# A change to a kernel

A Trainium2 kernel in Tile. Each change is traced through the code before it is run; then its result is given, and at the end why.

## The inputs

The reference program's inputs, by name, type and shape:

~~~text
x: float32 [4, 32, 128, 128]
L0_conv_norm1_w: float32 [1]
L0_conv_norm1_b: float32 [1]
L0_conv_Kcw: float32 [1, 32, 32, 17, 2]
L0_conv_Ksw: float32 [32, 1]
L0_conv_Qcw: float32 [1, 32, 32, 17, 2]
L0_conv_Qsw: float32 [32, 1]
L0_conv_Vcw: float32 [1, 32, 32, 17, 2]
L0_conv_Vsw: float32 [32, 1]
L0_conv_Pcw: float32 [32, 1, 64, 33, 2]
L0_conv_Psw: float32 [1, 32]
L0_conv_attn_w: float32 [1]
L0_conv_attn_b: float32 [1]
L0_conv_norm2_w: float32 [1]
L0_conv_norm2_b: float32 [1]
L0_conv_m0cw: float32 [1, 1, 64, 33, 2]
L0_conv_m0sw: float32 [1, 1]
L0_conv_m1cw: float32 [1, 1, 64, 33, 2]
L0_conv_m1sw: float32 [1, 1]
L0_conv_mon_w: float32 [1]
L0_conv_mon_b: float32 [1]
L1_attn_W1: float32 [256, 16]
L1_attn_b1: float32 [16]
L1_attn_w2: float32 [16, 1]
L1_attn_b2: float32 [1]
L1_ffn_router_w: float32 [128, 8]
L1_ffn_router_b: float32 [8]
L1_ffn_expert_w: float32 [8, 128, 128]
L1_ffn_expert_b: float32 [8, 128]
~~~

## The kernel

This version passes the check below. Parts that the changes do not touch are left out, as marked.

~~~python
import numpy as np
import concourse.bass as bass
import concourse.tile as tile
from concourse import mybir
from concourse.masks import make_identity
F32 = mybir.dt.float32
AF = mybir.ActivationFunctionType
ALU = mybir.AluOpType
AX = mybir.AxisListType
PSUM = bass.MemoryType.PSUM
P = 128
B, T, H, C = 4, 32, 128, 128
NH = 32
KX, KY = 64, 33
# ... lines 15 to 20 left out
NE = 8
IC = 1024
NB = IC // P
QC = 512
QB = QC // P
(N1W, N1B, AW, AB, N2W, N2B, MW, MB, S0, S1, B2) = range(11)
B1, W2, RB = 11, 27, 43
NSMALL = 51
def _constants():
    w = np.arange(P)
    kx = np.concatenate([np.arange(32), np.arange(-32, 0)])
# ... lines 32 to 62 left out
NK = 13
# ... lines 64 to 75 left out
def _inv_std(nc, small, out, var, eps, nhalf):
    n = out.shape[1]
    ve = small.tile([P, n], F32, name="ve", tag=f"ve{n}")
    nc.vector.tensor_scalar(ve, var, eps, None, ALU.add)
    nc.gpsimd.tensor_tensor(out, ve, nhalf.to_broadcast([P, n]), ALU.pow)
def layer0(
    tc, x, kcw, qcw, vcw, pcw, m0cw, m1cw, mcol0, heads, small_row, by_p, inv_cols, dram, x1
):
    nc = tc.nc
    pools = [tc.tile_pool(name="l0_const", bufs=1), tc.tile_pool(name="l0_ps", bufs=2, space=PSUM)]
    pools.append(tc.tile_pool(name="l0_x", bufs=2))
    const, ps, images = (p.__enter__() for p in pools)
    def load(b):
        xt = images.tile([P, T, C], F32, name=f"x_{b}", tag="x")
# ... lines 90 to 98 left out
    at = [0]
# ... lines 100 to 107 left out
    par = const.tile([P, NSMALL], F32, name="par")
    nc.sync.dma_start(out=par, in_=small_row.partition_broadcast(P))
    ident = const.tile([P, P], F32, name="ident")
# ... lines 111 to 119 left out
    for n, src in enumerate((m0cw, m1cw)):
# ... lines 121 to 138 left out
        nc.vector.tensor_tensor(h[:, 1:2], w[:, 1, 0:1], m[:, 1:2], ALU.subtract)
        nc.vector.tensor_scalar(h, h, 0.5, None, ALU.mult)
        cr = const.tile([P, KY], F32, name=f"cross{n}")
# ... lines 142 to 149 left out
        energy.append(en)
        cross.append(cr)
    w_re = const.tile([P, KA, NH], F32, name="w_re")
    w_im = const.tile([P, KA, NH], F32, name="w_im")
    qk = const.tile([NH, NH], F32, name="qk")
    gb = const.tile([P, 2, 2, NM], F32, name="gb")
    hs = const.tile([NH, 4], F32, name="hs")
    nc.scalar.dma_start(out=hs, in_=heads)
    ks, qs, vs, psw = (hs[:, i : i + 1] for i in range(4))
    pv = const.tile([2 * NH, 1], F32, name="pv")
    nc.scalar.dma_start(out=pv[:NH], in_=heads[:, 2:3])
    nc.scalar.dma_start(out=pv[NH:], in_=heads[:, 2:3])
    psw2 = const.tile([2 * NH, 1], F32, name="psw2")
# ... lines 163 to 165 left out
    with tc.tile_pool(name="l0_prep", bufs=1) as prep:
        def padded(src, name):
            raw = prep.tile([NH, 32, KA, 2], F32, name=f"{name}_raw")
            nc.sync.dma_start(out=raw, in_=src)
            out = []
            for ri in range(2):
                t = prep.tile([NH, KX, KA], F32, name=f"{name}_{ri}")
# ... lines 173 to 175 left out
                c0 = prep.tile([NH, KX], F32, name=f"{name}_c0_{ri}")
                nc.vector.tensor_copy(c0, t[:, :, 0])
                op = ALU.add if ri == 0 else ALU.subtract
                nc.vector.tensor_tensor(t[:, 1:, 0], c0[:, 1:], c0[:, :0:-1], op)
# ... lines 180 to 182 left out
                out.append(t)
# ... lines 184 to 187 left out
        nc.vector.tensor_scalar(k_re, k_re, ks, None, ALU.add)
        nc.vector.tensor_scalar(q_re, q_re, qs, None, ALU.add)
# ... lines 190 to 192 left out
        for part, (a, b, c, d, op) in enumerate(
            (
                (q_re, k_re, q_im, k_im, ALU.add),
                (q_im, k_re, q_re, k_im, ALU.subtract),
            )
        ):
# ... lines 199 to 205 left out
            dst = (w_re, w_im)[part]
            for y0 in range(0, KA, 16):
                n = min(16, KA - y0)
                pt = ps.tile([P, 16, NH], F32, name="pt", tag="a")
                for y in range(n):
                    nc.tensor.transpose(
                        pt[:, y, :],
                        wd[:, y0 + y].rearrange("n h x -> n (h x)"),
                        ident[:NH, :NH],
                    )
                nc.vector.tensor_copy(dst[:, y0 : y0 + n], pt[:, :n])
        nc.vector.memset(w_re[96:97, 0], 0.0)
        qk1 = prep.tile([NH, 1], F32, name="qk1")
        nc.vector.tensor_scalar(qk1, qs, ks, 128.0, ALU.mult, ALU.mult)
        qkd = prep.tile([NH, NH], F32, name="qkd")
        nc.vector.tensor_scalar(qkd, ident[:NH, :NH], qk1, None, ALU.mult)
# ... lines 222 to 226 left out
        pw = prep.tile([NH, KX, KY, 2], F32, name="pw")
        nc.sync.dma_start(out=pw, in_=pcw)
        p1 = prep.tile([NH, KX, KA], F32, name="p1")
        nc.vector.tensor_scalar(p1, pw[:, :, :KA, 0], psw, None, ALU.add)
        gd = dram.tile([2, NH, NM], F32, name="gd")
        for ri, (b, d, op) in enumerate(
            ((v_re, v_im, ALU.subtract), (v_im, v_re, ALU.add))
        ):
            g = prep.tile([NH, KX, KY], F32, name=f"g{ri}")
            nc.vector.tensor_scalar(g, pw[:, :, :, ri], vs, None, ALU.mult)
            nc.vector.tensor_mul(t1, p1, b)
            nc.vector.tensor_mul(t2, pw[:, :, :KA, 1], d)
# ... lines 239 to 247 left out
    work = [
        tc.tile_pool(name="l0_big", bufs=1),
        tc.tile_pool(name="l0_grp", bufs=2),
        tc.tile_pool(name="l0_small", bufs=1),
    ]
    big, grp, small = (p.__enter__() for p in work)
    pools += work
# ... lines 255 to 261 left out
    def per_image(name):
        return small.tile([P, T], F32, name=name, tag=name)
    def scalars(op, name, a, b):
        out = per_image(name)
        if isinstance(b, float) or b.shape[1] == 1:
# ... lines 267 to 270 left out
    def inv_std(name, var, n=T):
        ve, r, t = (one(f"{name}{k}", n) for k in ("_ve", "", "_t"))
        nc.vector.tensor_scalar(ve, var, 1e-5, None, ALU.add)
        nc.scalar.activation(r, ve, AF.Ln)
        nc.scalar.activation(r, r, AF.Exp, scale=-0.5)
# ... lines 276 to 280 left out
    def stats(name, st):
        pk = small.tile([P, 2, T], F32, name="pk", tag="pk")
        sq = small.tile([P, T, 2], F32, name="pk_sq", tag="pk_sq")
        nc.vector.tensor_tensor(pk[:, 0], st[:, :, 1], st[:, :, 4], ALU.add)
        nc.vector.tensor_tensor(pk[:, 1], st[:, :, 2], st[:, :, 5], ALU.add)
        nc.vector.tensor_mul(sq, st[:, :, 1::3], st[:, :, 1::3])
        nc.vector.scalar_tensor_tensor(
            pk[:, 1], pk[:, 1], 1.0 / 64, sq[:, :, 0], ALU.mult, ALU.add
        )
        nc.vector.tensor_tensor(pk[:, 1], pk[:, 1], sq[:, :, 1], ALU.add)
        m = ps.tile([P, 2, T], F32, name="m", tag="wide")
        nc.tensor.matmul(m, mean_w, pk, start=True, stop=True)
        mean, var = per_image(f"{name}_mean"), per_image(f"{name}_var")
        nc.vector.tensor_copy(mean, m[:, 0])
        nc.vector.tensor_mul(var, mean, mean)
        nc.vector.tensor_tensor(var, m[:, 1], var, ALU.subtract)
        return mean, var
    def forward(images, c1, c2, take, change=None):
        n = c1.shape[1]
        z = grp.tile([P, GI, 192], F32, name="z", tag="z")
        for k in range(0, GI, 2):
            pz = ps.tile([P, 2, 192], F32, name="pz", tag="a")
            for j in range(2):
                nc.tensor.matmul(pz[:, j], images[k + j], rows, start=True, stop=True)
            evacuate(z[:, k : k + 2], pz)
        if change is not None:
            change(z)
        for k in range(0, GI, 4):
            px = ps.tile([P, 4, n], F32, name="px", tag="b")
            for j in range(4):
                nc.tensor.matmul(px[:, j], z[:, k + j, :P], c1, start=True, stop=False)
                nc.tensor.matmul(px[:, j], z[:, k + j, 64:], c2, start=False, stop=True)
            take(k, px)
    def inverse(spec, take):
        for k in range(0, GI, 4):
# ... lines 316 to 318 left out
            v = grp.tile([2 * KY, 4, P], F32, name="v", tag="v", bufs=3)
            evacuate(v, pv2)
            four = ps.tile([P, 4, C], F32, name="four", tag="b")
# ... lines 322 to 328 left out
    def sums(name, matrix, src):
        m = ps.tile(list(src.shape), F32, name=name, tag="wide")
        nc.tensor.matmul(m, matrix, src, start=True, stop=True)
        return m
    def one(name, n=1):
        return small.tile([P, n], F32, name=name, tag=name)
    def image_sums(b, xt):
        rows8 = ps.tile([64, 4, C], F32, name="rows8", tag="wide")
        for g in GROUPS:
            xx2 = grp.tile([P, GI, C], F32, name="xx2", tag="pr", bufs=6)
            nc.scalar.activation(xx2, xt[:, g : g + GI], AF.Square)
            for h in range(2):
                m = g // 4 + h
                for k, src in enumerate((xt[:, 4 * m : 4 * m + 4], xx2[:, 4 * h : 4 * h + 4])):
                    nc.tensor.matmul(
                        rows8[32 * k : 32 * k + 32],
                        one_of_8[:, 7 - m : 39 - m],
                        src,
# ... lines 347 to 349 left out
        ev = grp.tile([64, 4, C], F32, name="ev", tag="v", bufs=3)
        nc.scalar.copy(ev, rows8)
        s12 = ps.tile([P, 2, 512], F32, name="s12", tag="wide")[:, :, :T]
        for j in range(4):
            for k in range(2):
                r = slice(32 * k, 32 * k + 8)
                nc.tensor.matmul(s12[:, k, j::4], ev[r, j], ident[r, r], start=True, stop=True)
        sv = small.tile([P, 2, T], F32, name="sv", tag="sv")
        nc.vector.tensor_copy(sv, s12)
        tot = one("tot", 2)
        nc.vector.tensor_reduce(tot, sv, AX.X, ALU.add)
        mg = sums("mg", group, tot)
        gm = one("gm")
        nc.vector.tensor_copy(gm, mg[:, 0:1])
        gv = one("gv")
        nc.vector.tensor_mul(gv, gm, gm)
        nc.vector.tensor_tensor(gv, mg[:, 1:2], gv, ALU.subtract)
        gr, _ = inv_std("gn_r", gv, 1)
        gs = one("gs")
        nc.vector.tensor_mul(gs, gm, gr)
        both = small.tile([P, 2, 32], F32, name="both", tag="both")
        nc.vector.tensor_scalar(both[:, 0], of_group, gr, None, ALU.mult)
        nc.vector.tensor_scalar(both[:, 1], of_group, gs, -1.0, ALU.mult, ALU.mult)
        by_group = small.tile([P, 2, 32], F32, name="by_group", tag="by_group")
        nc.vector.tensor_copy(by_group, sums("bg", ones, both))
        n = 1 + 2 * KY
        colg = small.tile([P, 2, n], F32, name="colg", tag="colg")
        nc.vector.tensor_scalar(colg[:, 0], cols1[:, :n], gr, None, ALU.mult)
        nc.vector.tensor_scalar(colg[:, 1], cols2[:, :n], gr, None, ALU.mult)
        m128 = one("m128")
        nc.vector.tensor_scalar(m128, gm, 128.0, None, ALU.mult)
        gs128 = one("gs128")
        nc.vector.tensor_scalar(gs128, gs, 128.0, None, ALU.mult)
        gg = one("gg")
        nc.vector.tensor_mul(gg, gs, gs128)
        gr2 = one("gr2")
        nc.vector.tensor_mul(gr2, gr, gr)
        grs = one("grs")
        nc.vector.tensor_scalar(grs, gs, gr, -2.0, ALU.mult, ALU.mult)
        y12 = small.tile([P, 2, T], F32, name="y12", tag="y12")
        nc.vector.tensor_scalar(y12[:, 0], sv[:, 0], gr, gs128, ALU.mult, ALU.subtract)
# ... lines 391 to 395 left out
        my = sums("my", ones, y12)
# ... lines 397 to 399 left out
        nc.vector.tensor_tensor(yv, my[:, 1], yv, ALU.subtract)
        yr, _ = inv_std("n1_r", yv)
        ysc = scalars(ALU.mult, "n1_s", yr, par[:, N1W : N1W + 1])
        return by_group, colg, m128, ysc
    normed = image_sums(0, loaded)
    for b in range(B):
        xt = loaded
# ... lines 407 to 411 left out
        for g in GROUPS:
            def scaled(k, px):
                i = slice(g + k, g + k + 4)
                nc.vector.tensor_tensor(
                    xx[:, i], px, ysc[:, i].unsqueeze(2).to_broadcast([P, 4, n]), ALU.mult
                )
            def less_mean(z):
                nc.vector.tensor_scalar(z[:, :, 0], z[:, :, 0], m128, None, ALU.subtract)
                nc.vector.tensor_scalar(z[:, :, P], z[:, :, P], m128, None, ALU.add)
            forward([xt[:, g + t] for t in range(GI)], colg[:, 0], colg[:, 1], scaled, less_mean)
# ... lines 422 to 425 left out
        nc.vector.tensor_copy(xf_of(0)[0:1], par[0:1, N1B : N1B + 1].to_broadcast([1, T]))
        nc.vector.tensor_copy(xi_of(0)[64:65], par[64:65, N1B : N1B + 1].to_broadcast([1, T]))
# ... lines 428 to 432 left out
        for part in range(2):
            nc.sync.dma_start(
                out=xd[:, part].rearrange("t x y -> x t y"),
                in_=xx[64 * part : 64 * part + 64, :, 1 + KY :],
# ... lines 437 to 439 left out
        for k, y0 in enumerate((1 + KY, 1)):
# ... lines 441 to 452 left out
        sod = grp.tile([T, T, T], F32, name="sod", tag="pr", bufs=6)
        nc.vector.tensor_tensor(
            sod,
            ident[:T, :T].unsqueeze(2).to_broadcast([T, T, T]),
            so.unsqueeze(1).to_broadcast([T, T, T]),
# ... lines 458 to 460 left out
        for yy in range(KA):
            xs_p = xp[:, yy].unsqueeze(2).to_broadcast(tt)
            xs_s = xm[:, yy].unsqueeze(2).to_broadcast(tt)
            pa = grp.tile(tt, F32, name="pa", tag="pr", bufs=6)
            pb = grp.tile(tt, F32, name="pb", tag="pr", bufs=6)
            for k, t in enumerate((pa, pb)):
                other = xm[:, k * KA + yy].unsqueeze(1).to_broadcast(tt)
# ... lines 468 to 471 left out
            for j, (wt, pp, h) in enumerate(
                (w, p, h) for w, p in ((w_re, pa), (w_im, pb)) for h in range(2)
            ):
                nc.tensor.matmul(
                    sp[32 * j : 32 * j + 32],
                    wt[:, yy],
# ... lines 478 to 481 left out
        spt = grp.tile([P, T, 16], F32, name="spt", tag="v", bufs=3)
# ... lines 483 to 500 left out
        ph = grp.tile(nn, F32, name="ph", tag="pr", bufs=6)
        mx = small.tile([2 * NH, 16], F32, name="mx", tag="mx")
        nc.vector.tensor_reduce(mx, sc.rearrange("n s t -> n t s"), AX.X, ALU.max)
        nc.vector.tensor_tensor(ph, sc, mx.unsqueeze(1).to_broadcast(nn), ALU.subtract)
        nc.scalar.activation(ph, ph, AF.Exp)
        sm = small.tile([2 * NH, 16], F32, name="sm", tag="mx")
        nc.vector.tensor_reduce(sm, ph.rearrange("n s t -> n t s"), AX.X, ALU.add)
        nc.vector.reciprocal(sm, sm)
        nc.vector.tensor_tensor(ph, ph, sm.unsqueeze(1).to_broadcast(nn), ALU.mult)
# ... lines 510 to 525 left out
        for h in range(2):
            r = slice(32 * h, 32 * h + 32)
            cm = ps.tile([P, T, 16], F32, name="cm", tag="a")
            nc.tensor.matmul(cm, pv[r].to_broadcast([NH, P]), ph[r], start=True, stop=True)
            cd = grp.tile([P, T, 16], F32, name="cd", tag="v", bufs=3)
            nc.vector.tensor_tensor(cd, cm, sel.unsqueeze(2).to_broadcast([P, T, 16]), ALU.mult)
            nc.vector.tensor_reduce(
                cp[:, 16 * h : 16 * h + 16], cd.rearrange("p s t -> p t s"), AX.X, ALU.add
            )
        nc.vector.tensor_add(cp, cp, same)
        bd = small.tile([P, 4, T], F32, name="bd", tag="bd")
        nc.vector.tensor_tensor(
            bd,
            block.unsqueeze(2).to_broadcast([P, 4, T]),
            cp.unsqueeze(1).to_broadcast([P, 4, T]),
            ALU.mult,
        )
        q = big.tile([P, T, C], F32, name=f"q_{b}", tag="q")
        def skips(c0):
            px = ps.tile([P, 4, P], F32, name="pxt", tag="a")
            for k in range(4):
                for j in range(4):
                    nc.tensor.matmul(
                        px[32 * j : 32 * j + 32, k],
                        xt[:, :, c0 + 4 * k + j],
                        ident,
# ... lines 552 to 554 left out
            xq = grp.tile([P, 4, P], F32, name="xq", tag="v", bufs=3)
            for k in range(4):
                g = c0 // 4 + k
                nc.scalar.activation(
                    xq[:, k],
                    px[:, k],
                    AF.Identity,
                    bias=by_group[:, 1, g : g + 1],
                    scale=by_group[:, 0, g : g + 1],
# ... lines 564 to 569 left out
            nc.scalar.copy(q[:, :, c0 : c0 + 16], sk.rearrange("w c t -> w t c"))
        rs = big.tile([P, KX, KY], F32, name=f"rs_{b}", tag="rs")
        at_c = 0
        for x0 in range(0, KX, NK):
            nk = min(NK, KX - x0)
            m = nk * KY
            po = ps.tile([P, NK * KY], F32, name="po", tag="a")[:, :m]
            for i in range(4):
                xb = grp.tile([P, 2, NK * KY], F32, name="xb", tag="xb", bufs=4)[:, :, :m]
                for r in range(2):
                    nc.sync.dma_start(
# ... lines 581 to 583 left out
                        .unsqueeze(1)
                        .to_broadcast([8, 16, m]),
# ... lines 586 to 589 left out
                for k in range(2):
                    for ri in range(2):
                        u = grp.tile([P, 2, NK * KY], F32, name="u", tag="pr", bufs=6)[:, :, :m]
                        gk = gb[:, k, ri, x0 * KY : x0 * KY + m].unsqueeze(1).to_broadcast([P, 2, m])
# ... lines 594 to 597 left out
                        for r in range(2):
                            j = 2 * ri + r
                            nc.tensor.matmul(
                                po[32 * j : 32 * j + 32],
# ... lines 602 to 606 left out
                if i % 2 and at_c < C:
                    skips(at_c)
                    at_c += 16
            nc.scalar.copy(rs[:, x0 : x0 + nk].rearrange("p x y -> p (x y)"), po)
        yf = big.tile([P, T, 2, KY], F32, name=f"yf_{b}", tag="spec")
        for y0 in range(0, KY, 8):
            n = min(8, KY - y0)
            py = ps.tile([P, 8, 2, T], F32, name="py", tag="b")
            for k in range(n):
                for part in range(2):
                    nc.tensor.matmul(
                        py[64 * part : 64 * part + 64, k],
                        rs[:, :, y0 + k],
                        comb[:, 32 * part : 32 * part + 64],
# ... lines 621 to 625 left out
        for g in GROUPS:
            def add_p(k, four):
                i = slice(g + k, g + k + 4)
# ... lines 629 to 632 left out
        qm, qv = stats("q", st)
        qr, _ = inv_std("q_r", qv)
        ra = scalars(ALU.mult, "ra", qr, par[:, AW : AW + 1])
        va = scalars(ALU.mult, "va", ra, ra)
        nc.vector.tensor_mul(va, va, qv)
        r2, _ = inv_std("r2", va)
        nc.vector.tensor_mul(r2, r2, ra)
        nc.vector.tensor_scalar(r2, r2, par[:, N2W : N2W + 1], None, ALU.mult)
        xr = xt
# ... lines 642 to 646 left out
        def spectra(layer, src):
# ... lines 648 to 650 left out
            shape = [P, 4, 2, KY]
            def over_modes(ri):
                return w[:, ri].unsqueeze(1).unsqueeze(1).to_broadcast(shape)
            def halves(t):
                return t.rearrange("p t (r y) -> p t r y", r=2)
            for g in GROUPS:
                def weighted(k, px):
                    i = slice(g + k, g + k + 4)
                    part = grp.tile([P, 4, 2 * KY], F32, name="part", tag="part", bufs=3)
                    nc.scalar.activation(sq[:, i], px[:, :, KY : 2 * KY], AF.Square)
                    nc.vector.tensor_tensor(
                        halves(spec[:, i]), halves(px[:, :, KY:]), over_modes(0), ALU.mult
                    )
                    nc.vector.tensor_tensor(
                        halves(part), halves(px[:, :, : 2 * KY]), over_modes(1), ALU.mult
                    )
                    nc.gpsimd.tensor_tensor(spec[:, i], spec[:, i], part, ALU.add)
                forward([src[:, g + t] for t in range(GI)], cols1[:, 1:], cols2[:, 1:], weighted)
            nc.vector.memset(spec[0:1, :, 0], 0.0)
            return spec, sq
        def weighed(name, sq, weights):
            t = big.tile([P, T, KY], F32, name="wsq", tag="xx")
            nc.vector.tensor_tensor(
                t, sq, weights.unsqueeze(1).to_broadcast([P, T, KY]), ALU.mult
            )
            s = per_image(f"{name}_s")
            nc.vector.tensor_reduce(s, t, AX.X, ALU.add)
# ... lines 678 to 686 left out
        r0, ve = inv_std("r0", v0)
        hq = scalars(ALU.mult, "hq", ve, r0)
        nc.vector.tensor_scalar(hq, hq, par[:, S0 : S0 + 1], None, ALU.mult)
        hs0 = scalars(ALU.mult, "hs0", r0, r2)
        hb = scalars(ALU.mult, "hb", r2, qm)
        nc.vector.tensor_scalar(hb, hb, -1.0, par[:, N2B : N2B + 1], ALU.mult, ALU.add)
        nc.vector.tensor_scalar(hb, hb, par[:, S0 : S0 + 1], None, ALU.mult)
        gl = big.tile([P, T, C], F32, name=f"g_{b}", tag="y")
        st = grp.tile([P, T, 6], F32, name="st", tag="st")
        for g in GROUPS:
            def gelu(k, four):
                for j in range(4):
# ... lines 699 to 702 left out
                    nc.scalar.activation(
# ... lines 704 to 706 left out
                        bias=hb[:, t : t + 1],
                        scale=hs0[:, t : t + 1],
# ... lines 709 to 715 left out
        glm, glv = stats("gl", st)
# ... lines 717 to 719 left out
        r1, _ = inv_std("r1", v1)
        s1 = par[:, S1 : S1 + 1]
# ... lines 722 to 728 left out
        rm, _ = inv_std("rm", v1)
        nc.vector.tensor_scalar(rm, rm, par[:, MW : MW + 1], None, ALU.mult)
        c3 = scalars(ALU.mult, "c3", rm, r1)
        c2 = scalars(ALU.mult, "c2", rm, s1)
        cq = scalars(ALU.mult, "cq", ra, qm)
        cg = scalars(ALU.mult, "cg", c2, glm)
        nc.vector.tensor_tensor(cq, cq, cg, ALU.add)
        nc.vector.tensor_scalar(cq, cq, -1.0, par[:, AB : AB + 1], ALU.mult, ALU.add)
        nc.vector.tensor_scalar(cq, cq, par[:, MB : MB + 1], None, ALU.add)
        for g in GROUPS:
            i = slice(g, g + GI)
            for t in range(g, g + GI):
                nc.scalar.activation(
                    gl[:, t],
                    gl[:, t],
                    AF.Identity,
                    bias=cq[:, t : t + 1],
                    scale=c2[:, t : t + 1],
                )
            nc.gpsimd.tensor_tensor(xr[:, i], xr[:, i], gl[:, i], ALU.add)
            def last(k, four):
                for j in range(4):
                    t = g + k + j
                    nc.vector.scalar_tensor_tensor(
                        xr[:, t], four[:, j], c3[:, t : t + 1], xr[:, t], ALU.mult, ALU.add
                    )
            inverse(spec[:, i], last)
            nc.sync.dma_start(out=x1[b, i].rearrange("t w c -> w t c"), in_=xr[:, i])
    for p in reversed(pools):
        p.__exit__(None, None, None)
def layer1(tc, x1, w1t_in, signs, vec17, expert_w, expert_b, router_w, small_row, out):
    nc = tc.nc
    nblk = T
    pools = [
        tc.tile_pool(name="l1_const", bufs=1),
        tc.tile_pool(name="l1_keys", bufs=2),
        tc.tile_pool(name="l1_work", bufs=2),
        tc.tile_pool(name="l1_small", bufs=2),
        tc.tile_pool(name="l1_ps", bufs=1, space=PSUM),
    ]
    const, keys, work, small, ps = (p.__enter__() for p in pools)
    tc.keep_in_program_order(nc.scalar.preload_act_table_set("natural_log_exp_and_others"))
    ident = const.tile([P, P], F32, name="ident1")
    make_identity(nc, ident)
    par = const.tile([P, NSMALL], F32, name="par1")
    nc.sync.dma_start(out=par, in_=small_row.partition_broadcast(P))
    nhalf = const.tile([P, 1], F32, name="nhalf1")
    nc.vector.memset(nhalf, -0.5)
    wr = const.tile([P, NE], F32, name="wr")
# ... lines 778 to 788 stand in the diff
        in_=later,
# ... lines 790 to 796 stand in the diff
    for e in range(NE):
        nc.vector.memset(rank[:, e : e + 1], float(NE - e))
    centre = const.tile([P, P + 1], F32, name="centre")
    nc.vector.tensor_scalar(centre[:, :P], ident, 1.0 / C, None, ALU.subtract)
# ... lines 801 to 806 stand in the diff
    nc.sync.dma_start(out=w1t, in_=w1t_in)
    v17 = const.tile([A + 1, 2], F32, name="v17")
    nc.sync.dma_start(out=v17, in_=vec17)
    mq, mk = (const.tile([P, P], F32, name=n) for n in ("mq", "mk"))
    for s, dst in ((0, mq), (1, mk)):
        pm = misc("pm")
        nc.tensor.matmul(pm[:, :P], w1t[:, s], sg[:A], start=True, stop=True)
        nc.vector.tensor_copy(dst, pm[:, :P])
    pv = misc("pv")
# ... lines 816 to 847 stand in the diff
            nc.tensor.transpose(pt[:, j * P : (j + 1) * P], src[:, 4 * h + j, :], ident)
# ... lines 849 to 892 stand in the diff
                q = (k0 + k) % QB * P
                nc.tensor.matmul(
                    pa[:, k], att[(k0 + k) // QB][:, q : q + P], centre, start=True, stop=True
                )
            rden = small.tile([P, 2, 1], F32, name="rden", tag="rden")
            nc.vector.tensor_scalar(rden, pa[:, :, C:], 1e-10, None, ALU.add)
            nc.vector.reciprocal(rden, rden)
            for k in range(2):
                nc.vector.scalar_tensor_tensor(
                    xc[:, k0 + k], pa[:, k, :C], rden[:, k], xc[:, k0 + k], ALU.mult, ALU.add
# ... lines 903 to 979 stand in the diff
    def begin(c):
        b, i0 = chunks[c]
        if i0 == 0:
            own = (keys.tile([P, nblk, C], F32, name=f"kx_{b}", tag="kx"),) + tuple(
                keys.tile([P, nblk * P], F32, name=f"{n}_{b}", tag=n) for n in ("ke", "kf")
# ... lines 985 to 1053 stand in the diff
                e = work.tile([P, QC], F32, name="e", tag="e", bufs=5)
                live[v, "e"] = e
# ... lines 1056 to 1098 stand in the diff
    import concourse.bacc as bacc
    from concourse.bass_utils import run_bass_kernel_spmd
    l0 = {k[8:]: np.asarray(v) for k, v in inputs.items() if k.startswith("L0_conv_")}
    l1 = {k[3:]: np.asarray(v) for k, v in inputs.items() if k.startswith("L1_")}
    by_p, inv_cols = _constants()
    row = [l0[k] for k in ("norm1_w", "norm1_b", "attn_w", "attn_b", "norm2_w", "norm2_b")]
    row += [l0["mon_w"], l0["mon_b"], l0["m0sw"], l0["m1sw"], l1["attn_b2"]]
    row += [l1["attn_b1"], l1["attn_w2"], l1["ffn_router_b"]]
    heads = [l0["Ksw"], l0["Qsw"], l0["Vsw"], l0["Psw"].reshape(NH, 1)]
    arrays = {
        "x": np.asarray(inputs["x"]),
        "kcw": l0["Kcw"][0],
        "qcw": l0["Qcw"][0],
        "vcw": l0["Vcw"][0],
        "pcw": l0["Pcw"][:, 0],
        "m0cw": l0["m0cw"][0, 0],
        "m1cw": l0["m1cw"][0, 0],
        "mcol0": np.stack([l0[k][0, 0, -np.arange(KX) % KX, 0] for k in ("m0cw", "m1cw")]),
        "heads": np.concatenate(heads, 1),
        "small_row": np.concatenate([r.reshape(-1) for r in row]),
        "by_p": by_p,
        "inv_cols": inv_cols,
        "w1t": np.transpose(l1["attn_W1"].reshape(2, P, A), (2, 0, 1)),
        "signs": _signs(),
        "vec17": np.stack(
            [
                np.concatenate([l1["attn_b1"].reshape(-1), np.zeros(1, np.float32)]),
                np.concatenate([l1["attn_w2"].reshape(-1), l1["attn_b2"].reshape(-1)]),
            ],
            1,
        ),
        "expert_w": l1["ffn_expert_w"],
        "expert_b": l1["ffn_expert_b"],
        "router_w": l1["ffn_router_w"],
    }
    arrays = {f"in_{k}": np.ascontiguousarray(v) for k, v in arrays.items()}
    nc = bacc.Bacc("TRN2", target_bir_lowering=False, num_devices=1)
    t = {
        k[3:]: nc.dram_tensor(k, v.shape, mybir.dt.from_np(v.dtype), kind="ExternalInput").ap()
        for k, v in arrays.items()
    }
    out = nc.dram_tensor("out", (B, T, H, C), F32, kind="ExternalOutput").ap()
    with tile.TileContext(nc) as tc, tc.tile_pool(
        name="dram", bufs=1, space=bass.MemoryType.DRAM
    ) as dram:
        x1 = dram.tile([B, T, H, C], F32, name="x1")
        layer0(
# ... lines 1146 to 1149 left out
            x1,
        )
        layer1(
            tc,
            x1,
            *(t[k] for k in ("w1t", "signs", "vec17", "expert_w", "expert_b", "router_w", "small_row")),
# ... lines 1156 to 1159 left out
~~~

## The check

Each version is built for the chip and then run in the instruction-level simulator with its race detector on. The run must end, and the outputs must be finite and agree with the reference within bounds. A version can fail by a data race, a semaphore race, a deadlock, NaN or inf, wrong values, a read of memory that it has not written, or a refusal by the build. The simulator fills memory that was never written with NaN and refuses most reads of bytes that still belong to an earlier tile. Tile gives a tile its slot at its first write; tiles of one tag take their slots in the order in which the code first writes them, while other ready work may be reordered; a deadlock over slots is found when the kernel is built.

## Change 1, to the kernel above

~~~diff
--- before.py
+++ after.py
@@ -778,11 +778,7 @@
     nc.sync.dma_start(out=wr, in_=router_w)
     we = const.tile([P, NE, C], F32, name="we")
     nc.scalar.dma_start(out=we, in_=expert_w.rearrange("e d c -> d e c"))
-    ebd = const.tile([NB * NE, NB, C], F32, name="ebd")
-    nc.gpsimd.memset(ebd, 0.0)
-    for k in range(NB):
-        nc.scalar.dma_start(out=ebd[k * NE : (k + 1) * NE, k], in_=expert_b)
-    later = const.tile([P, P], F32, name="later")
+    later = const.tile([P, 2, P], F32, name="later")
     nc.gpsimd.memset(later, 1.0)
     nc.gpsimd.affine_select(
         out=later,
@@ -790,7 +786,7 @@
         compare_op=ALU.is_gt,
         fill=0.0,
         base=0,
-        pattern=[[1, P]],
+        pattern=[[0, 2], [1, P]],
         channel_multiplier=-1,
     )
     rank = const.tile([P, NE], F32, name="rank")
@@ -801,6 +797,23 @@
     nc.vector.memset(centre[:, P:], 1.0 / C)
     def misc(name):
         return ps.tile([P, 512], F32, name=name, tag="m")
+    mean = const.tile([P, P], F32, name="mean")
+    nc.vector.memset(mean, 1.0 / C)
+    eb = work.tile([P, NE, C], F32, name="eb", tag="xt", bufs=1)
+    nc.scalar.dma_start(
+        out=eb.rearrange("p e c -> p (e c)"),
+        in_=expert_b.rearrange("e c -> (e c)").partition_broadcast(P),
+    )
+    for w, row in (
+        (wr, par[:, RB : RB + NE]),
+        (we[:, :4].rearrange("p e c -> p (e c)"), eb[:, :4].rearrange("p e c -> p (e c)")),
+        (we[:, 4:].rearrange("p e c -> p (e c)"), eb[:, 4:].rearrange("p e c -> p (e c)")),
+    ):
+        n = w.shape[1]
+        pm = misc("pm")[:, :n]
+        nc.tensor.matmul(pm, mean, w, start=True, stop=True)
+        nc.vector.tensor_tensor(w, w, pm, ALU.subtract)
+        nc.vector.scalar_tensor_tensor(w, row, 1.0 / C, w, ALU.mult, ALU.add)
     sg = const.tile([A + 1, P], F32, name="sg")
     nc.sync.dma_start(out=sg, in_=signs)
     w1t = const.tile([A, 2, P], F32, name="w1t")
@@ -816,32 +829,41 @@
     nc.tensor.matmul(pv[:, :2], sg, v17, start=True, stop=True)
     sgv = const.tile([P, 2], F32, name="sgv")
     nc.vector.tensor_copy(sgv, pv[:, :2])
-    kbias = sgv[:, 0:1]
+    one = const.tile([P, 1], F32, name="one1")
+    nc.vector.memset(one, 1.0)
+    pc = misc("pc")
+    for k, m in enumerate((mk, mq)):
+        nc.tensor.matmul(pc[:, k : k + 1], m, one, start=True, stop=True)
+    off = const.tile([P, 2], F32, name="off")
+    nc.vector.tensor_scalar(off, pc[:, :2], -1.0, None, ALU.mult)
+    nc.vector.tensor_tensor(off[:, 0:1], off[:, 0:1], sgv[:, 0:1], ALU.add)
+    kbias, qbias = off[:, 0:1], off[:, 1:2]
     kmul = const.tile([P, 1], F32, name="kmul")
     nc.vector.tensor_scalar(kmul, sgv[:, 1:2], 1.0 / DSCALE, None, ALU.mult)
-    def norm_pieces(src, dst):
+    NONE, SOME, KEEPS, KEPT = range(4)
+    def norm_pieces(src, dst, nb):
         st = small.tile([P, NB, 6], F32, name="st", tag="ln_st")
         mv = small.tile([P, NB, 2], F32, name="mv", tag="ln_mv")
         r = small.tile([P, NB], F32, name="r", tag="ln_r")
+        mr = small.tile([P, NB], F32, name="mr", tag="ln_mr")
         def stats(k0):
             for k in range(k0, k0 + 4):
                 nc.vector.bn_stats(st[:, k], src[:, k])
         def scale():
-            for k in range(NB):
+            for k in range(nb):
                 nc.vector.bn_aggr(mv[:, k], st[:, k])
-            _inv_std(nc, small, r, mv[:, :, 1], 1e-5, nhalf)
+            v = slice(0, nb)
+            nc.gpsimd.tensor_scalar(r[:, v], mv[:, v, 1], 1e-5, None, ALU.add)
+            nc.gpsimd.tensor_tensor(r[:, v], r[:, v], nhalf.to_broadcast([P, nb]), ALU.pow)
+            nc.gpsimd.tensor_tensor(mr[:, v], mv[:, v, 0], r[:, v], ALU.mult)
+            nc.gpsimd.tensor_scalar(mr[:, v], mr[:, v], 1.0, None, ALU.subtract)
         def apply(k0):
-            for k in range(k0, k0 + 4):
-                nc.vector.tensor_scalar(
-                    dst[:, k], src[:, k], mv[:, k, 0:1], r[:, k : k + 1], ALU.subtract, ALU.mult
+            for k in range(k0, k0 + 2):
+                nc.gpsimd.tensor_scalar(
+                    dst[:, k], src[:, k], r[:, k : k + 1], mr[:, k : k + 1], ALU.mult, ALU.subtract
                 )
-        return [
-            (False, lambda: stats(0)),
-            (False, lambda: stats(4)),
-            (False, scale),
-            (False, lambda: apply(0)),
-            (False, lambda: apply(4)),
-        ]
+        pieces = [(NONE, lambda k=k: stats(k)) for k in range(0, nb, 4)] + [(NONE, scale)]
+        return pieces + [(NONE, lambda k=k: apply(k)) for k in range(0, nb, 2)]
     def transpose_half(src, xt, h):
         pt = misc("pt")
         for j in range(4):
@@ -849,44 +871,42 @@
         nc.vector.tensor_copy(xt[:, h * 512 : (h + 1) * 512], pt)
     def prepare(b, i0, own):
         kx, ke, kf = own
-        xc = work.tile([P, NB, C], F32, name="xc", tag="xc", bufs=5)
+        xc = work.tile([P, NB, C], F32, name="xc", tag="xc")
         nc.sync.dma_start(out=xc, in_=x1[b, i0 : i0 + NB].rearrange("t w c -> w t c"))
-        xn = work.tile([P, NB, C], F32, name="xn", tag="xn", bufs=1)
+        own_kx = kx[:, i0 : i0 + NB]
         xt = work.tile([P, IC], F32, name="xt", tag="xt", bufs=1)
         qe, qf = (work.tile([P, IC], F32, name=n, tag=n) for n in ("qe", "qf"))
         def exchange(dst, src):
             nc.sync.dma_start(out=dst[:64], in_=src[64:])
             nc.sync.dma_start(out=dst[64:], in_=src[:64])
-        def plus_one():
-            nc.gpsimd.tensor_scalar(kx[:, i0 : i0 + NB], xn, 1.0, None, ALU.add)
         def as_keys(h):
             i = slice(i0 * P + h * 512, i0 * P + (h + 1) * 512)
             pz = misc("pz")
             nc.tensor.matmul(pz, mk, xt[:, h * 512 : (h + 1) * 512], start=True, stop=True)
             nc.scalar.activation(ke[:, i], pz, AF.Exp, bias=kbias)
             ks = work.tile([P, 512], F32, name="ks", tag="ks", bufs=1)
-            nc.vector.tensor_scalar(ks, ke[:, i], kmul, None, ALU.mult)
+            nc.gpsimd.tensor_scalar(ks, ke[:, i], kmul, None, ALU.mult)
             exchange(kf[:, i], ks)
         def as_queries(h):
             i = slice(h * 512, (h + 1) * 512)
             pz = misc("pz")
             nc.tensor.matmul(pz, mq, xt[:, i], start=True, stop=True)
-            nc.scalar.activation(qe[:, i], pz, AF.Exp)
+            nc.scalar.activation(qe[:, i], pz, AF.Exp, bias=qbias)
             exchange(qf[:, i], qe[:, i])
-        norm = norm_pieces(xc, xn)
-        pieces = [(False, lambda: None)] * 2 + norm[:4]
-        pieces.append((True, lambda: (norm[4][1](), transpose_half(xn, xt, 0))))
-        pieces.append((True, lambda: (plus_one(), transpose_half(xn, xt, 1))))
+        pieces = [(NONE, lambda: None)] * 2 + norm_pieces(xc, own_kx, NB)
+        pieces += [(SOME, lambda h=h: transpose_half(own_kx, xt, h)) for h in range(2)]
         for h in range(2):
-            pieces.append((True, lambda h=h: as_keys(h)))
-            pieces.append((True, lambda h=h: as_queries(h)))
-        return xc, (qe, qf), pieces
-    def finish(b, i0, xc, att):
-        fe = [P, NB, NE]
+            pieces.append((SOME, lambda h=h: as_keys(h)))
+            pieces.append((SOME, lambda h=h: as_queries(h)))
+        return (qe, qf), pieces
+    def finish(b, i0, nb, att):
+        fe = [P, nb, NE]
         def over_e(t):
             return t.unsqueeze(2).to_broadcast(fe)
         def stat(tag):
-            return small.tile([P, NB], F32, name=tag, tag=tag, bufs=1)
+            return small.tile([P, NB], F32, name=tag, tag=tag)[:, :nb]
+        xc = work.tile([P, NB, C], F32, name="xc", tag="xc")
+        nc.sync.dma_start(out=xc[:, :nb], in_=x1[b, i0 : i0 + nb].rearrange("t w c -> w t c"))
         def attention(k0):
             pa = misc("pa")[:, : 2 * (C + 1)].rearrange("p (k c) -> p k c", c=C + 1)
             for k in range(2):
@@ -903,77 +923,72 @@
                 )
         x2 = work.tile([P, NB, C], F32, name="x2", tag="x2", bufs=1)
         x2t = work.tile([P, IC], F32, name="x2t", tag="x2t", bufs=1)
-        pb, hot1, hot2, v, wgt = (
-            small.tile(fe, F32, name=n, tag=n, bufs=1) for n in ("pb", "hot1", "hot2", "hot_v", "wgt")
+        hot1, hot2, wgt = (
+            small.tile([P, NB, NE], F32, name=n, tag=n)[:, :nb] for n in ("hot1", "hot2", "wgt")
         )
         top1, top2, vm, w1 = (stat(n) for n in ("top1", "top2", "vm", "w1"))
-        wt = small.tile([NB * NE, P], F32, name="wt", tag="wt", bufs=1)
-        def logits():
-            pl = misc("pl")[:, : NB * NE].rearrange("p (k e) -> p k e", e=NE)
-            for k in range(NB):
-                nc.tensor.matmul(pl[:, k], x2t[:, k * P : (k + 1) * P], wr, start=True, stop=True)
-            nc.vector.tensor_tensor(
-                pb, pl, par[:, RB : RB + NE].unsqueeze(1).to_broadcast(fe), ALU.add
-            )
+        at = {}
         def greatest(top, hot):
-            nc.vector.tensor_reduce(top, pb, AX.X, ALU.max)
-            nc.vector.tensor_tensor(v, pb, over_e(top), ALU.is_equal)
+            pl, v = at["pl"], at["v"]
+            nc.vector.tensor_reduce(top, pl, AX.X, ALU.max)
+            nc.vector.tensor_tensor(v, pl, over_e(top), ALU.is_equal)
             nc.vector.tensor_tensor(v, v, rank.unsqueeze(1).to_broadcast(fe), ALU.mult)
             nc.vector.tensor_reduce(vm, v, AX.X, ALU.max)
             nc.vector.tensor_tensor(hot, v, over_e(vm), ALU.is_equal)
         def first():
+            bank = misc("pl")
+            at["pl"], at["v"] = (
+                bank[:, i * nb * NE : (i + 1) * nb * NE].rearrange("p (k e) -> p k e", e=NE)
+                for i in range(2)
+            )
+            pl = at["pl"]
+            for k in range(nb):
+                nc.tensor.matmul(pl[:, k], x2t[:, k * P : (k + 1) * P], wr, start=True, stop=True)
             greatest(top1, hot1)
-            nc.vector.scalar_tensor_tensor(pb, hot1, -1e30, pb, ALU.mult, ALU.add)
+            nc.vector.scalar_tensor_tensor(pl, hot1, -1e30, pl, ALU.mult, ALU.add)
         def second():
             greatest(top2, hot2)
-            nc.vector.tensor_tensor(top2, top2, top1, ALU.subtract)
+            nc.gpsimd.tensor_tensor(top2, top2, top1, ALU.subtract)
+        def share():
             nc.scalar.activation(top2, top2, AF.Exp)
+            nc.scalar.activation(w1, top2, AF.Ln, bias=one)
+            nc.scalar.activation(w1, w1, AF.Exp, scale=-1.0)
         def weights():
-            nc.vector.tensor_scalar(w1, top2, 1.0, None, ALU.add)
-            nc.vector.reciprocal(w1, w1)
-            nc.vector.tensor_tensor(top2, top2, w1, ALU.mult)
-            nc.vector.tensor_tensor(hot1, hot1, over_e(w1), ALU.mult)
-            nc.vector.tensor_tensor(hot2, hot2, over_e(top2), ALU.mult)
-            nc.vector.tensor_add(wgt, hot1, hot2)
-        def weights_t():
-            pw = misc("pw")[: NB * NE, :P]
-            nc.tensor.transpose(pw, wgt.rearrange("p k e -> p (k e)"), ident)
-            nc.vector.tensor_copy(wt, pw)
-        def biases(k0):
-            pe = misc("pe").rearrange("p (k c) -> p k c", c=C)
-            nc.tensor.matmul(pe, wt, ebd[:, k0 : k0 + 4], start=True, stop=True)
-            nc.vector.tensor_tensor(xc[:, k0 : k0 + 4], xc[:, k0 : k0 + 4], pe, ALU.add)
+            nc.gpsimd.tensor_tensor(top2, top2, w1, ALU.mult)
+            nc.gpsimd.tensor_tensor(hot1, hot1, over_e(w1), ALU.mult)
+            nc.gpsimd.tensor_tensor(hot2, hot2, over_e(top2), ALU.mult)
+            nc.gpsimd.tensor_tensor(wgt, hot1, hot2, ALU.add)
         def experts(k, e0):
             px = misc("px").rearrange("p (e c) -> p e c", c=C)
             nc.tensor.matmul(
                 px, x2t[:, k * P : (k + 1) * P], we[:, e0 : e0 + 4], start=True, stop=True
             )
-            xe = work.tile([P, 4, C], F32, name="xe", tag="xe")
-            nc.vector.tensor_tensor(
-                xe, px, wgt[:, k, e0 : e0 + 4].unsqueeze(2).to_broadcast([P, 4, C]), ALU.mult
-            )
-            nc.vector.tensor_tensor(xe[:, 0:2], xe[:, 0:2], xe[:, 2:4], ALU.add)
-            nc.gpsimd.tensor_tensor(xe[:, 0], xe[:, 0], xe[:, 1], ALU.add)
-            nc.gpsimd.tensor_tensor(xc[:, k], xc[:, k], xe[:, 0], ALU.add)
-            if k == NB - 1 and e0:
-                nc.sync.dma_start(out=out[b, i0 : i0 + NB].rearrange("t w c -> w t c"), in_=xc)
-        pieces = [(True, lambda k=k: attention(k)) for k in range(0, NB, 2)]
-        pieces += norm_pieces(xc, x2)
-        pieces += [(True, lambda h=h: transpose_half(x2, x2t, h)) for h in range(2)]
-        pieces += [(True, logits), (False, first), (False, second), (False, weights)]
-        pieces += [(True, weights_t)]
-        pieces += [(True, lambda k=k: biases(k)) for k in range(0, NB, 4)]
+            for e in range(4):
+                nc.vector.scalar_tensor_tensor(
+                    xc[:, k], px[:, e], wgt[:, k, e0 + e : e0 + e + 1], xc[:, k], ALU.mult, ALU.add
+                )
+            if k == nb - 1 and e0:
+                nc.sync.dma_start(
+                    out=out[b, i0 : i0 + nb].rearrange("t w c -> w t c"), in_=xc[:, :nb]
+                )
+        pieces = [(NONE, lambda: None)] * 2
+        pieces += [(SOME, lambda k=k: attention(k)) for k in range(0, nb, 2)]
+        pieces += norm_pieces(xc, x2, nb)
+        pieces += [(SOME, lambda h=h: transpose_half(x2, x2t, h)) for h in range(nb // 4)]
+        pieces += [(KEEPS, first), (KEPT, second), (NONE, share), (NONE, weights)]
         pieces += [
-            (True, lambda k=k, e=e: experts(k, e)) for k in range(NB) for e in range(0, NE, 4)
+            (SOME, lambda k=k, e=e: experts(k, e)) for k in range(nb) for e in range(0, NE, 4)
         ]
         return pieces
     chunks = [(b, i0) for b in range(B) for i0 in range(0, nblk, NB)]
     units = []
     for c, (b, i0) in enumerate(chunks):
         for h in range(2):
-            last = i0 + h * QB + QB - 1
-            for jb in range(last + 1):
-                units.append((c, h, jb, max(0, jb - (i0 + h * QB)) * P, jb == last))
+            j0 = i0 + h * QB
+            for jb in range(j0 + 1):
+                units.append((c, h, 0, False, ((jb, 0, 0, QC),)))
+            units.append((c, h, 2 * P, False, ((j0 + 2, 2 * P, 2 * P, QC),)))
+            units.append((c, h, 0, True, ((j0 + 1, P, P, QC), (j0 + 3, 3 * P, 0, P))))
     state = {}
     sums = {}
     live = {}
@@ -985,69 +1000,76 @@
             )
         else:
             own = state[c - 1][0]
-        xc, qs, pieces = prepare(b, i0, own)
-        state[c] = (own, xc, qs)
+        qs, pieces = prepare(b, i0, own)
+        state[c] = (own, qs)
         return pieces
     def operands(u, part):
-        c, h, jb, lo, _ = units[u]
-        k, q = state[c][0][1 + part], state[c][2][part]
-        j = slice(jb * P, (jb + 1) * P)
-        i = slice(h * QC + lo, (h + 1) * QC)
+        c, h, _, _, parts = units[u]
+        k, q = state[c][0][1 + part], state[c][1][part]
         for g, r0, n in ((0, 0, 64), (1, 64, 32), (2, 96, 32)):
             r0 = (r0 + 64 * part) % P
-            yield g, k[r0 : r0 + n, j], q[r0 : r0 + n, i]
+            for jb, q0, c0, c1 in parts:
+                j = slice(jb * P, (jb + 1) * P)
+                i = h * QC + q0
+                yield g, c0, c1, k[r0 : r0 + n, j], q[r0 : r0 + n, i : i + c1 - c0]
     def products(u):
         todo = []
         if u < len(units):
             d = ps.tile([P, 3, 512], F32, name="d", tag="d")
             live[u, "d"] = d
-            todo.append([(d[:, g, units[u][3] :], g, k, q) for g, k, q in operands(u, 0)])
+            todo.append([(d[:, g, c0:c1], g, k, q) for g, c0, c1, k, q in operands(u, 0)])
         if 0 <= u - 1 < len(units):
             n = ps.tile([P, 1, 512], F32, name="n0", tag="n0"), ps.tile(
                 [P, 2, 512], F32, name="n1", tag="n1"
             )
             live[u - 1, "n"] = n
             dst = (n[0][:, 0], n[1][:, 0], n[1][:, 1])
-            todo.append([(dst[g][:, units[u - 1][3] :], g, k, q) for g, k, q in operands(u - 1, 1)])
+            todo.append([(dst[g][:, c0:c1], g, k, q) for g, c0, c1, k, q in operands(u - 1, 1)])
         for groups in ((0,), (1, 2)):
             for part in todo:
                 for o, g, k, q in part:
                     if g in groups:
                         nc.tensor.matmul(o, k, q, start=True, stop=True)
     def attend(u):
-        c, h, jb, lo, is_last = units[u]
+        c, h, _, is_last, parts = units[u]
         kx = state[c][0][0]
-        if jb == 0:
+        if parts[0][0] == 0:
             sums[c, h] = ps.tile([P, 512], F32, name="po", tag="o")
         po = sums[c, h]
         e = live.pop((u, "e"))
-        nc.tensor.matmul(
-            po[:, lo:], kx[:, jb], e[:, lo:], start=jb == 0, stop=is_last, skip_group_check=True
-        )
+        for jb, q0, c0, c1 in parts:
+            nc.tensor.matmul(
+                po[:, q0 : q0 + c1 - c0],
+                kx[:, jb],
+                e[:, c0:c1],
+                start=jb == 0,
+                stop=is_last and q0 > 2 * P,
+                skip_group_check=True,
+            )
         if is_last:
-            att = work.tile([P, QC], F32, name="att", tag="att", bufs=5)
+            att = work.tile([P, QC], F32, name="att", tag="att", bufs=7)
             nc.vector.tensor_copy(att, po)
             sums[c, h] = att
     starts = []
     u0 = 0
     for c in range(1, len(chunks)):
-        starts.append((max(0, u0 - 4), c))
+        starts.append((max(0, u0 - 8), c))
         u0 += sum(1 for v in units if v[0] == c - 1)
     for _, piece in begin(0):
         piece()
-    todo, ending = [], []
+    todo, ended, ending, kept = [], [], [], False
     with tc.manual_schedule():
         for u in range(len(units) + 4):
             products(u)
             if u < len(units):
-                lo = units[u][3]
+                lo = units[u][2]
                 r = work.tile([P, 3, QC], F32, name="r", tag="r", bufs=3)
                 live[u, "r"] = r
                 d = live.pop((u, "d"))
                 nc.scalar.activation(r[:, :, lo:], d[:, :, lo:], AF.Ln, scale=1.0 / DSCALE)
             if 0 <= u - 1 < len(units):
                 v = u - 1
-                lo = units[v][3]
+                lo = units[v][2]
                 r, n = live.pop((v, "r")), live.pop((v, "n"))
                 for g, part in ((slice(0, 1), n[0]), (slice(1, 3), n[1])):
                     nc.vector.tensor_tensor(r[:, g, lo:], part[:, :, lo:], r[:, g, lo:], ALU.mult)
@@ -1056,43 +1078,43 @@
                 nc.gpsimd.tensor_tensor(e[:, lo:], r[:, 0, lo:], r[:, 1, lo:], ALU.add)
                 nc.gpsimd.tensor_tensor(e[:, lo:], e[:, lo:], r[:, 2, lo:], ALU.add)
             if u < len(units):
-                lo = units[u][3]
+                lo = units[u][2]
                 r = live[u, "r"]
                 nc.scalar.activation(r[:, :, lo:], r[:, :, lo:], AF.Exp, scale=-1.0)
             if 0 <= u - 2 < len(units):
-                c, h, jb, lo, _ = units[u - 2]
+                c, h, lo, _, parts = units[u - 2]
                 e = live[u - 2, "e"]
                 nc.scalar.activation(e[:, lo:], e[:, lo:], AF.Exp)
-                if jb >= chunks[c][1] + h * QB:
-                    nc.gpsimd.tensor_tensor(e[:, lo : lo + P], e[:, lo : lo + P], later, ALU.mult)
+                if parts[0][0] >= chunks[c][1] + h * QB:
+                    own = e[:, lo : lo + len(parts) * P].rearrange("p (k c) -> p k c", c=P)
+                    nc.gpsimd.tensor_tensor(own, own, later[:, : len(parts)], ALU.mult)
             if 0 <= u - 4 < len(units):
                 attend(u - 4)
-                c, h, _, _, is_last = units[u - 4]
-                if is_last and h == 1:
-                    ending.append(c)
+                c, h, _, is_last, _ = units[u - 4]
+                if is_last and c == len(chunks) - 1:
+                    b, i0 = chunks[c]
+                    ending.append((b, i0 + h * QB, QB, [sums[c, h]]))
+                elif is_last and h == 1:
+                    ending.append((*chunks[c], NB, [sums[c, h] for h in range(2)]))
             if starts and u >= starts[0][0] and not todo:
                 todo = begin(starts.pop(0)[1])
-            if ending and not isinstance(ending[0], list):
-                c = ending[0]
-                ending[0] = finish(*chunks[c], state[c][1], [sums[c, h] for h in range(2)])
-            uses_pe = False
-            if todo:
-                uses_pe, piece = todo.pop(0)
-                piece()
-            for _ in range(2 if len(ending) > 1 else 1):
-                if ending and ending[0] and not (uses_pe and ending[0][0][0]):
-                    pe, piece = ending[0].pop(0)
-                    uses_pe = uses_pe or pe
-                    piece()
-                    if not ending[0]:
-                        ending.pop(0)
+            if not ended and ending:
+                ended = finish(*ending.pop(0))
+            pe = False
+            for n, pieces in ((1, todo), (2, ended)):
+                while n and pieces:
+                    kind = pieces[0][0]
+                    bank = kept and pieces is not ended
+                    if kind and (pe or bank or n == 1 and pieces is ended):
                         break
-        while ending:
-            if not isinstance(ending[0], list):
-                c = ending[0]
-                ending[0] = finish(*chunks[c], state[c][1], [sums[c, h] for h in range(2)])
-            for _, piece in ending.pop(0):
-                piece()
+                    pe = pe or kind > 0
+                    kept = kind == KEEPS if pieces is ended else kept
+                    pieces.pop(0)[1]()
+                    n -= 1
+        while ended or ending:
+            if not ended:
+                ended = finish(*ending.pop(0))
+            ended.pop(0)[1]()
     for p in reversed(pools):
         p.__exit__(None, None, None)
 def kernel(**inputs):
~~~

### Trace

1. Hunks, in order.
- Constants: `ebd` removed; `later` becomes [P,2,P], pattern `[[0,2],[1,P]]`.
- New `mean`, `eb` (tag "xt", bufs 1); `wr` and `we` are centred and take bias/C, through bank "m".
- New `one`, `off`, `qbias`, and `kbias` redefined; `norm_pieces` gains `nb` and `mr`; apply and, but for `bn_aggr`, scale now run on GpSimd.
- `prepare`: "xc" drops from bufs 5 to the pool's 2; `xn` goes, the norm writes `kx`.
- `finish`: loads its own `xc`; small tiles get 2 slots.
- Logits and `v` stay in PSUM; experts add straight from `px`.
- Units get `parts`; `operands`, `products`, `attend` loop over them; "att" bufs 7.
- `starts` lead 8; new piece scheduler with `kept`.

2. Algebra. Apply gives src·r − (mean·r − 1) = norm + 1, the old `plus_one` value. `matmul(pc, m, one)` yields column sums of `mk`, `mq`; `off` negates them, cancelling the +1 in `pz`, and column 0 adds `sgv[:,0]`. For experts, centred columns sum to zero, so (xn+1)·w' = xn·w − mean·Σxn + b + (b/C)·Σxn, with Σxn = 0. Result xn·w + b, weighted by `wgt` as the removed `biases` did. The router is the same. `share`: exp(−ln(1+top2)) equals the old reciprocal. Values hold up to table error.

3. Operands. `eb` is 4 KiB, as `xt`; it is DMA-written, last read in the constant loop, before the first `xt` write. `pm` widths 8, 512, 512 fit one bank. All new GpSimd operands (`mv`, `r`, `mr`, `ke`, `top2`, `hot1`, `e` among them) are SBUF. In `greatest`, each VectorE instruction has one PSUM tensor input: `pl` with `top`, `v` with `rank`, `v` with `vm`, `hot1` with `pl`. The Trainium skill, "PSUM — Partial Sum Buffer", allows one such input and 4-byte writes; all are fp32. `v` (columns 64..128 for nb=8) is written by `is_equal` before it is read. With nb=4, `stats(0)` writes `st[:,0:4]` and `scale` reads `range(nb)`; only `transpose_half` h=0 runs, and `x2t` is read below column 512. SBUF: xc loses 12 KiB, xn 4, xe 4, ebd 4; att gains 4. The total shrinks. PSUM stays d3+n0 1+n1 2+o1+m1 = 8 banks.

4. Units for j0=0: (jb0, cols 0..512), (jb2, 256..512, lo 256), then last ((1, q0 128, d cols 128..512), (3, q0 384, d cols 0..128)), lo 0. The last unit fills d[0:512] wholly, so `Ln` on `d[:, :, 0:]` reads written bytes. Two `start=True` matmuls share a bank, each single, so nothing accumulates. Query slices: i=128, length 384; i=384, length 128; both end at 512. Mask: last unit `e[:,0:256]` holds diagonal 3, then diagonal 1; the middle unit masks 256..384; jb=j0 masks 0..128. In `attend`, only jb==0 starts and covers all 512 columns; the later writes 256..512, 128..512, 384..512 add on set bits. `parts[0][0]==0` holds only for the first unit. Each key block meets the same queries as before.

5. Counts. Per half j0+3 units; chunks give 10, 26, 42, 58, that is 136 per batch. Chunk starts U: 0, 10, 36, 78, 136. `starts`: (0,c1), (2,c2), (28,c3), (70,c4), (128,c5), (138,c6). `prepare` has 2+7+2+4 = 15 pieces, one per step; `finish` for nb=8 has 2+4+7+2+4+16 = 35.

6. Are keys traced before they are read? c1: pieces u=0..14. Units 10.. are h=0, jb 0..7 need `qe[:, :512]`, `as_queries(0)` at u=12 by count, while `products(10)` reads `state[1][1][0]` at u=10. Checking: index 0,1 idle; 2,3 stats; 4 scale; 5..8 apply; 9,10 transposes; 11 `as_keys(0)`; 12 `as_queries(0)`; 13, 14 the h=1 pair. `begin(1)` runs at u=0, since starts[0] is max(0, 0−8)=0, and piece k runs at the end of step u=k: the todo loop has n=1, `pe` False, `kept` False, so one piece pops per step.

7. The read. At u=10 `products(10)` runs first in the step. units[10] = (1, 0, 0, False, ((0,0,0,512),)): chunk 0 has h=0 units 0..2 and h=1 units 3..9 (jb 0..4, then two). `operands(10, 0)` yields `q = state[1][1][0]`, chunk 1's `qe`, slice `q[0:64, 0:512]`, and `nc.tensor.matmul(o, k, q)` is traced. The only writer, `nc.scalar.activation(qe[:, i], pz, AF.Exp, bias=qbias)`, is traced at the end of u=12. Steps 10, 11 and 12 therefore read `qe` of chunk 1 with no earlier write under that name, and steps 11 and 12 read `qf` likewise.

8. Against the passing version. There chunk 0 had 4+8 = 12 units, and `prepare` had 2+4+1+1+4 = 12 pieces, at u=0..11, `as_queries(0)` at u=9, before `products(12)`. The change shortens chunk 0 to 10 units and lengthens `prepare` to 15 pieces. The lead of 8 cannot help: it is clamped at 0 for c=1. Line 980 to 984 of `begin` and the listed hunks are printed; no line delays the unit loop while `todo` is unfinished. The suspicion stands.

9. Recount of the norm list: `stats` for range(0,8,4) is 2, `scale` 1, `apply` for range(0,8,2) is 4, so 7. With 2 idle pieces and 2 transposes, indices 0..10 are used, and 11, 12 are confirmed. `finish` for chunk 0 starts at u=13 (`attend(9)`), too late to shift anything, and it could only delay.

10. Which form? `qe` (tag "qe", 2 slots) gets its slot at first write. Chunk 0 holds one slot; chunk 1's tile is read before any write. A read-after-write edge cannot exist for an unwritten tile, so the matmul reads unwritten or foreign bytes. The activation at u=12 comes behind ScalarE work that depends on those matmuls (`Ln` of `d` for u=10), so it cannot land first if program order is kept. How the builder treats a read of a tile with no writer, the Trainium skill does not say; a build-time refusal or slot deadlock is possible.

11. Remaining places, briefly. "xc" with 2 slots: prepare(1) u=0, finish(0) u=13, prepare(2) u=15; prepare(1)'s tile is last read at u=8, so a slot is free. prepare(3) at u=30 follows prepare(2)'s release at u=23, finish(0) holding the other. Bank "m": after `first` (KEEPS) `kept` blocks todo's SOME pieces until `second` pops, so no `misc` write intervenes while `pl` is live. Batch start c4 (U=136) and c5 (start 128, U=146) have leads of 66 and 18 steps, enough for 15 pieces.

12. Forecast. Arithmetic, operands and space hold. The certain fault is the matmul in `products(10)` reading chunk 1's `qe` two steps before `as_queries(0)` is traced. It is expected to show as a read of memory not written, with a build refusal the second possibility.

Verdict before the run: it reads memory that it has not written, or goes out of bounds (chance of passing: 6 in 100).

### Result

The version read memory that it had not written, or went out of bounds.

~~~text
RuntimeError: Attempt to read data for sbuf tensor qe_9603 (id: 1252) accessed memory that's potentially conflicting with
  - g_3_8774 (line 694, 
~~~

## Trying a fix

Steps 6 to 8 found it: `qe_9603` (id 1252) is chunk 1's `qe`, read before its first write, over bytes last held by layer 0's `g_3_8774` (line 694). The message is cut after that. `as_queries(0)` must be traced by step 9.

~~~diff
--- before.py
+++ after.py
@@ -1102,5 +1102,5 @@
                 ended = finish(*ending.pop(0))
             pe = False
-            for n, pieces in ((1, todo), (2, ended)):
+            for n, pieces in ((2 if u < 5 else 1, todo), (2, ended)):
                 while n and pieces:
                     kind = pieces[0][0]
~~~

Two pieces in each of steps 0 to 4 trace indices 0 to 9, one PE piece among them. Indices 10 to 14 follow in steps 5 to 9, so `as_queries(0)` lands at step 7, before `products(10)`. Chunk 2 then begins at step 10 and writes `qe` at 22, after the last read of chunk 0's `qe` at step 9. No tile is added. The remaining risk is a later fault that the early stop hid. Chance of passing: 85 in 100.

The patched version passed the check.

The run confirms that tracing chunk 1's writers ahead of `products(10)` removes the fault, and that no later fault was hidden in the checked path; the patched version was not run on a chip. This is a cure: the writers now stand before the readers. It gives up the even spread of one preparation piece a step in steps 0 to 4, and `u < 5` is tied to these counts. The printed code shows no other chunk with this shortfall.

## Why change 1 failed

The rule is trace order: a read is ordered behind a write only when the write was traced first. Here `products(u)` opens each step and the pieces close it, and the two runs, which differ only in when the pieces are traced, bear the rule out.

A chip would be harmed too (not run): the Trainium skill, "PSUM — Partial Sum Buffer", states that matmuls start and complete in program order, so in traced order the matmuls of `products(10)` precede the `pz` matmul that feeds `qe` and read stale bytes.

The trace in hindsight. The forecast was right, and steps 6 and 7 decided it. Step 6's "h=0, jb 0..7" is short by one for the units that take one whole key block: `range(j0 + 1)` with j0=8 gives jb 0..8. Step 3 places "`hot1` with `pl`" in `greatest`; that instruction stands in `first`. Neither affects the finding.

Step 10 left the builder's behaviour open. The result settles it: the kernel built, with no refusal or slot deadlock, and the simulator refused the read because the bytes belonged to an earlier tile. The trace named no second fault, and the patched version showed none.

To carry over. When a change alters the number of steps in a hand-scheduled loop or the number of preparation pieces spread over them, count for every chunk, the one with the least lead first, the step at which each tile's writer is traced against the step of its first reader. A lead clamped by `max(0, ...)` adds nothing for the first chunk that is prepared inside the loop.
